# A change to a kernel

A Trainium2 kernel in Tile for eight cores. Each change is traced through the code before it is run; then its result is given, and at the end why.

## The inputs

From the reference program:

~~~python
kernel_name = 'mk_adj_resnorm_d2_adj_r2_ea862b'
~~~

The reference program's inputs, by name, type and shape, before any split over the cores:

~~~text
x: bfloat16 [4096, 256]
adj: bfloat16 [4096, 4096]
L0_gnn_W1: bfloat16 [256, 256]
L0_gnn_b1: bfloat16 [256]
L0_gnn_asrc1: bfloat16 [256]
L0_gnn_adst1: bfloat16 [256]
L0_gnn_W2: bfloat16 [256, 256]
L0_gnn_b2: bfloat16 [256]
L0_gnn_asrc2: bfloat16 [256]
L0_gnn_adst2: bfloat16 [256]
L1_gnn_wq0: bfloat16 [256, 256]
L1_gnn_bq0: bfloat16 [256]
L1_gnn_wk0: bfloat16 [256, 256]
L1_gnn_bk0: bfloat16 [256]
L1_gnn_wv0: bfloat16 [256, 256]
L1_gnn_bv0: bfloat16 [256]
L1_gnn_wres: bfloat16 [256, 256]
L1_gnn_bres: bfloat16 [256]
L1_gnn_wq1: bfloat16 [256, 256]
L1_gnn_bq1: bfloat16 [256]
L1_gnn_wk1: bfloat16 [256, 256]
L1_gnn_bk1: bfloat16 [256]
L1_gnn_wv1: bfloat16 [256, 256]
L1_gnn_bv1: bfloat16 [256]
~~~

## The kernel

This version passes the check below.

~~~python
from contextlib import ExitStack
import concourse.bass as bass
import concourse.tile as tile
from concourse import mybir
BF = mybir.dt.bfloat16
F32 = mybir.dt.float32
ALU = mybir.AluOpType
ACTF = mybir.ActivationFunctionType
AX = mybir.AxisListType
GROUPS = [list(range(8))]
SAFE = 30.0
LATE1, LATE2 = 24, 20
XW = 272
def input_shard_spec():
    return {"adj": (("core_a", "core_b", "hbm"), None)}
def kernel(tc, ins, outs):
    with ExitStack() as es:
        _body(tc, tc.nc, ins, outs[0], es)
def _weave(fg, bg, per):
    bg = iter(bg)
    for _ in fg:
        for _ in range(per):
            f = next(bg, None)
            if f is not None:
                f()
    for f in bg:
        f()
def _body(tc, nc, ins, out, es):
    V, S, G, T = nc.vector, nc.scalar, nc.gpsimd, nc.tensor
    keep = es.enter_context(tc.sbuf_pool(name="keep", bufs=1))
    work = es.enter_context(tc.sbuf_pool(name="work", bufs=2))
    ps_big = es.enter_context(tc.psum_pool(name="ps_big", bufs=4))
    ps_tp = es.enter_context(tc.psum_pool(name="ps_tp", bufs=2))
    ps_mi = es.enter_context(tc.psum_pool(name="ps_mi", bufs=2))
    def K(shape, dt, name):
        return keep.tile(shape, dt, name=name)
    def tp_tile():
        return ps_tp.tile([128, 1024], BF, name="tp")
    def mi_tile():
        return ps_mi.tile([128, 512], F32, name="mi")
    def big_tile():
        return ps_big.tile([128, 512], F32, name="big")
    adjT = K([128, 4, 8, 512], BF, "adjT")
    h1a = [K([128, 8, XW], BF, f"h1a{r}") for r in range(4)]
    ident = K([128, 128], BF, "ident")
    ones = K([128, 128], BF, "ones")
    xown = K([128, 4, 256], BF, "xown")
    h0s = K([128, 4, XW], BF, "h0s")
    x1f = K([128, 4, 256], F32, "x1f")
    h1s = K([128, 4, XW], BF, "h1s")
    x1Ts = K([128, 4, 2, 128], BF, "x1Ts")
    epsc = K([128, 4], F32, "epsc")
    V.memset(epsc[:], -0.5)
    eps5 = K([128, 1], F32, "eps5")
    V.memset(eps5[:], 1e-5)
    eroot = K([128, 1], F32, "eroot")
    pid = nc.sync.partition_id()
    G.memset(ident[:], 0.0)
    G.affine_select(out=ident[:], in_=ident[:], compare_op=ALU.not_equal, fill=1.0, base=0,
                    pattern=[[-1, 128]], channel_multiplier=1)
    G.memset(ones[:], 1.0)
    g_mask = ExitStack()
    gat = g_mask.enter_context(tc.sbuf_pool(name="gat", bufs=1))
    g_x = ExitStack()
    gx = g_x.enter_context(tc.sbuf_pool(name="gx", bufs=1))
    g_st = ExitStack()
    wst = es.enter_context(tc.sbuf_pool(name="wst", bufs=1, side="right"))
    early = g_st.enter_context(tc.sbuf_pool(name="early", bufs=1, side="right"))
    stage = g_st.enter_context(tc.sbuf_pool(name="stage", bufs=4, side="right"))
    defer1 = g_st.enter_context(tc.sbuf_pool(name="defer1", bufs=10, side="right"))
    mask = gat.tile([128, 4, 8, 512], BF, name="mask")
    h0a = [gx.tile([128, 8, XW], BF, name=f"h0a{r}") for r in range(4)]
    def load_bc(name):
        t = early.tile([128, 256], BF, name="bc_" + name)
        nc.sync.dma_start(out=t[:], in_=ins[name][:].partition_broadcast(128))
        return t
    def load_wx(name):
        t = early.tile([128, 2, 258], BF, name="wx_" + name)
        nc.sync.dma_start(out=t[:, :, 0:256], in_=ins[name].rearrange("(c p) d -> p c d", p=128))
        return t
    nc.sync.dma_start(out=xown[:], in_=ins["x"][bass.ds(pid * 512, 512), :].rearrange("(r p) d -> p r d", p=128))
    W1 = load_wx("L0_gnn_W1")
    a1s, a1d, b1b = load_bc("L0_gnn_asrc1"), load_bc("L0_gnn_adst1"), load_bc("L0_gnn_b1")
    stages = []
    def load_adj(R, after=None):
        st = stage.tile([128, 4, 512], BF, name="st")
        d = nc.sync.dma_start(out=st[:],
                              in_=ins["adj"].rearrange("(r p) j -> p r j", p=128)[:, :, R * 512:(R + 1) * 512])
        if after is not None:
            tc.add_manual_dep(d.ins, after.ins.name,
                              mybir.DependencyInfo(mybir.DependencyClass.Sync, mybir.DependencyReason.DATA),
                              reason="the row exchange goes first on the DMA rings")
        stages.append(st)
    load_adj(0)
    adiag = early.tile([128, 4, 128], BF, name="adiag")
    load_adj(1)
    W2 = load_wx("L0_gnn_W2")
    a2s, a2d = load_bc("L0_gnn_asrc2"), load_bc("L0_gnn_adst2")
    b2s = []
    def load_rest(after):
        for R in range(2, 8):
            load_adj(R, after if R == 2 else None)
        for r in range(4):
            nc.sync.dma_start(out=adiag[:, r, :],
                              in_=ins["adj"][r * 128:(r + 1) * 128, bass.ds(pid * 512 + r * 128, 128)])
        b2s.append(load_bc("L0_gnn_b2"))
    wq = [wst.tile([128, 2, 256], BF, name=f"w_wq{i}") for i in range(2)]
    wk = [wst.tile([128, 2, 256], BF, name=f"w_wk{i}") for i in range(2)]
    wv = [wst.tile([128, 2, 256], BF, name=f"w_wv{i}") for i in range(2)]
    wres = wst.tile([128, 2, 256], BF, name="w_wres")
    bqc = [K([128, 2], BF, f"c_bq{i}") for i in range(2)]
    brow = K([128, 3, 256], BF, "brow")
    G.memset(brow[:], 0.0)
    def load_attention_weights():
        for i in range(2):
            for t, w in ((wq, "wq"), (wk, "wk"), (wv, "wv")):
                nc.sync.dma_start(out=t[i][:], in_=ins[f"L1_gnn_{w}{i}"].rearrange("(c p) d -> p c d", p=128))
            nc.sync.dma_start(out=bqc[i][:], in_=ins[f"L1_gnn_bq{i}"].rearrange("(c p) -> p c", p=128),
                              allow_slow_non_contiguous=True)
        nc.sync.dma_start(out=wres[:], in_=ins["L1_gnn_wres"].rearrange("(c p) d -> p c d", p=128))
        for k, name in enumerate(("L1_gnn_bv0", "L1_gnn_bres", "L1_gnn_bv1")):
            nc.sync.dma_start(out=brow[0:1, k, :], in_=ins[name][:].unsqueeze(0))
    def score_vectors(Wm, a_s, a_d, tag):
        wc = K([128, 2, 2], F32, "wc" + tag)
        for c in range(2):
            for k, a in enumerate((a_s, a_d)):
                junk = work.tile([128, 256], F32, name="y4", bufs=5)
                V.scalar_tensor_tensor(out=junk[:], in0=Wm[:, c, 0:256], scalar=1.0, in1=a[:], op0=ALU.mult,
                                       op1=ALU.mult, accum_out=wc[:, c, k:k + 1])
        lo = K([128, 2, 2], BF, "wlo" + tag)
        V.tensor_copy(out=Wm[:, :, 256:258], in_=wc[:])
        V.tensor_tensor(out=lo[:], in0=wc[:], in1=Wm[:, :, 256:258], op=ALU.subtract)
        return lo
    def score_rows(Wm, lo, tag):
        wh = K([128, 2, 2], F32, "wh" + tag)
        wl = K([128, 2, 2], F32, "wl" + tag)
        V.tensor_copy(out=wh[:], in_=Wm[:, :, 256:258])
        V.tensor_copy(out=wl[:], in_=lo[:])
        rep = K([128, 2, 2, 128], BF, "wrep" + tag)
        for k in range(2):
            for c in range(2):
                S.activation(out=rep[:, k, c, :], in_=ones[:], func=ACTF.Copy, scale=(wh if k == 0 else wl)[:, c, 1:2])
        return rep
    def linear(Wm, lo, bb, xT, hs):
        ps = mi_tile()
        for c in range(2):
            T.matmul(ps[:, 0:258], xT[:, c, :], Wm[:, c, :], start=(c == 0), stop=False)
        for c in range(2):
            T.matmul(ps[:, 256:258], xT[:, c, :], lo[:, c, :], start=False, stop=(c == 1))
        V.tensor_tensor(out=hs[:, 0:256], in0=ps[:, 0:256], in1=bb[:], op=ALU.add)
        return V.tensor_copy(out=scores_of(hs), in_=ps[:, 256:258])
    def scores_of(rows):
        return rows[..., 258:262].bitcast(F32)
    def tpose(src):
        tp = tp_tile()
        for c in range(2):
            T.transpose(tp[:, c * 128:(c + 1) * 128], src[:, c * 128:(c + 1) * 128], ident[:])
        return tp[:, 0:256].rearrange("p (c r) -> p c r", c=2)
    def ecopy(eng, out, in_):
        if eng is S:
            S.copy(out=out, in_=in_)
        else:
            eng.tensor_copy(out=out, in_=in_)
    def gather(cc, sem, dst, src):
        i32 = mybir.dt.int32
        inc = cc.remote_dma_broadcast_einops(dst.bitcast(i32), src.bitcast(i32), remote_sem=sem,
                                             repeat="R p f -> S p R f")
        cc.wait_inc(sem, inc, acquire=[dst])
    def flatT(t):
        return t.rearrange("p c i -> p (c i)")
    cc_stack = ExitStack()
    cc = cc_stack.enter_context(tc.collective(
        replica_groups=GROUPS, sems=8, shared_outs=[t[:] for t in h0a + h1a]))
    sems = list(cc.sems)
    def gat_g_tiles(tag):
        return gat.tile([128, 512], BF, name="G" + tag), gat.tile([128, 512], F32, name="sdb" + tag)
    def gat_g(tiles, xT4, rep, a=0, b=4):
        Gt, sdb = tiles
        ps = mi_tile()
        q = slice(a * 128, b * 128)
        n = 0
        for c in range(2):
            for k in range(2):
                T.matmul(ps[:, q], rep[:, k, c, :], xT4[:, a:b, c, :], start=(n == 0), stop=(n == 3))
                n += 1
        S.activation(out=Gt[:, q], in_=ps[:, q], func=ACTF.Exp, scale=0.8)
        return lambda: S.copy(out=sdb[:, q], in_=ps[:, q])
    def adj_block(b, eng=S):
        R, rr = b // 2, b % 2
        tp = tp_tile().rearrange("p (a i) -> p a i", a=2)
        for k in range(2):
            r = rr * 2 + k
            for rt in range(4):
                T.transpose(tp[:, k, rt * 128:(rt + 1) * 128], stages[R][:, rt, r * 128:(r + 1) * 128], ident[:])
        ecopy(eng, adjT[:, rr * 2:rr * 2 + 2, R, :], tp)
    def mask_block(b):
        R, rr = b // 2, b % 2
        V.tensor_scalar(out=mask[:, rr * 2:rr * 2 + 2, R, :], in0=adjT[:, rr * 2:rr * 2 + 2, R, :], scalar1=0.0,
                        scalar2=None, op0=ALU.not_equal)
    g_order = ExitStack()
    g_order.enter_context(tc.manual_schedule())
    G.memset(h0s[:, :, 256:XW], 1.0)
    xoT = early.tile([128, 4, 2, 128], BF, name="xoT")
    for r in range(4):
        ecopy(S, xoT[:, r], tpose(xown[:, r, :]))
    lo1 = score_vectors(W1, a1s, a1d, "1")
    rep1 = score_rows(W1, lo1, "1")
    for r in range(4):
        last = linear(W1, lo1, b1b, xoT[:, r], h0s[:, r, :])
        gather(cc, sems[r], h0a[r][:], h0s[:, r, :])
    load_rest(last)
    load_attention_weights()
    G1, sdb1 = gat_g_tiles("1")
    adj_block(0)
    gat_g((G1, sdb1), xoT, rep1)
    lo2 = score_vectors(W2, a2s, a2d, "2")
    adj0 = K([128, 4], F32, "adj0")
    def own_diagonal():
        for r in range(4):
            junk = work.tile([128, 256], F32, name="y4", bufs=5)
            V.scalar_tensor_tensor(out=junk[:, 0:128], in0=adiag[:, r, :], scalar=1.0, in1=ident[:], op0=ALU.mult,
                                   op1=ALU.mult, accum_out=adj0[:, r:r + 1])
        V.tensor_scalar(out=adj0[:], in0=adj0[:], scalar1=0.0, scalar2=None, op0=ALU.is_equal)
    def gat_diag(sc, tag):
        ug = K([128, 3, 4], F32, "ug" + tag)
        Dg = gat.tile([128, 4, 128], BF, name="Dg" + tag)
        S.activation(out=ug[:, 0, :], in_=sc[:, :, 0], func=ACTF.Exp)
        S.activation(out=ug[:, 1, :], in_=sc[:, :, 0], func=ACTF.Exp, scale=0.2)
        S.activation(out=ug[:, 2, :], in_=sc[:, :, 1], func=ACTF.Exp, scale=0.8)
        yield Dg
        V.tensor_tensor(out=ug[:, 0, :], in0=ug[:, 0, :], in1=ug[:, 2, :], op=ALU.mult)
        V.tensor_tensor(out=ug[:, 0, :], in0=ug[:, 0, :], in1=ug[:, 1, :], op=ALU.max)
        V.tensor_tensor(out=ug[:, 0, :], in0=ug[:, 0, :], in1=adj0[:], op=ALU.mult)
        yield
        for r in range(4):
            S.activation(out=Dg[:, r, :], in_=ident[:], func=ACTF.Copy, scale=ug[:, 0, r:r + 1])
        yield
    def key_max(gmx, ha):
        for r in range(4):
            V.tensor_reduce(out=gmx[:, r:r + 1], in_=scores_of(ha[r]), axis=AX.XY, op=ALU.max, apply_absolute_value=True)
    def key_factors(uv, ha, r):
        s = scores_of(ha[r])
        S.activation(out=uv[:, 0, r, :], in_=s[:, :, 0], func=ACTF.Exp)
        S.activation(out=uv[:, 1, r, :], in_=s[:, :, 0], func=ACTF.Exp, scale=0.2)
        S.mul(out=uv[:, 2, r, :], in_=s[:, :, 0], mul=0.8)
        S.mul(out=uv[:, 3, r, :], in_=s[:, :, 0], mul=0.2)
    def guard(maxes, tag):
        m = K([128, 1], F32, "gm" + tag)
        V.tensor_reduce(out=m[:], in_=maxes, axis=AX.X, op=ALU.max)
        ok = K([128, 1], BF, "gok" + tag)
        V.tensor_scalar(out=ok[:], in0=m[:], scalar1=SAFE, scalar2=None, op0=ALU.is_le)
        yield
        ps = mi_tile()
        T.matmul(ps[:, 0:1], ones[:], ok[:], start=True, stop=True)
        yield
        bad = K([128, 1], mybir.dt.int32, "gbad" + tag)
        S.activation(out=bad[:], in_=ps[:, 0:1], func=ACTF.Copy, scale=-1.0, bias=128.0)
        yield bad
    def true_max_gat(Z, sc, hl, x_own, x_of, lateP):
        a = work.tile([128, 512], F32, name="El", bufs=1)
        sd = work.tile([128, 3, 4], F32, name="slow_s", bufs=1)
        nm = work.tile([128, 3, 4], F32, name="slow_m", bufs=1)
        V.tensor_copy(out=sd[:, 0, :], in_=sc[:, :, 1])
        V.tensor_scalar(out=sd[:, 1, :], in0=sc[:, :, 1], scalar1=0.2, scalar2=None, op0=ALU.mult)
        V.tensor_tensor(out=sd[:, 2, :], in0=sc[:, :, 0], in1=sc[:, :, 1], op=ALU.add)
        V.scalar_tensor_tensor(out=sd[:, 2, :], in0=sd[:, 2, :], scalar=0.2, in1=sd[:, 2, :], op0=ALU.mult, op1=ALU.max)
        V.tensor_scalar(out=nm[:, 0, :], in0=sd[:, 2, :], scalar1=-1.0, scalar2=None, op0=ALU.mult)
        def steps(use):
            with tc.For_i(0, 8) as R:
                bc = mi_tile()
                for r in range(4):
                    for q in range(2):
                        dg = work.tile([128, 128], BF, name="slow_d", bufs=2)
                        V.tensor_scalar(out=dg[:], in0=ident[:], scalar1=hl[q][:, r, bass.ds(R, 1)], scalar2=None,
                                        op0=ALU.mult)
                        T.matmul(bc[:, r * 128:(r + 1) * 128], ones[:], dg[:], start=(q == 0), stop=(q == 1))
                for rt in range(4):
                    S.activation(out=a[:], in_=bc[:], func=ACTF.Identity, bias=sd[:, 1, rt:rt + 1], scale=0.2)
                    V.scalar_tensor_tensor(out=a[:], in0=bc[:], scalar=sd[:, 0, rt:rt + 1], in1=a[:], op0=ALU.add,
                                           op1=ALU.max)
                    tp = tp_tile()
                    for r in range(4):
                        m = work.tile([128, 128], BF, name="slow_d", bufs=2)
                        V.tensor_copy(out=m[:], in_=mask[:, r, bass.ds(R, 1), rt * 128:(rt + 1) * 128]
                                      .rearrange("p a i -> p (a i)"))
                        T.transpose(tp[:, r * 128:(r + 1) * 128], m[:], ident[:])
                    pen = work.tile([128, 512], BF, name="E", bufs=5)
                    V.tensor_scalar(out=pen[:], in0=tp[:, 0:512], scalar1=-1.0, scalar2=1e30, op0=ALU.add, op1=ALU.mult)
                    V.tensor_tensor(out=a[:], in0=a[:], in1=pen[:], op=ALU.add)
                    use(R, rt)
        def row_max(R, rt):
            V.tensor_reduce(out=nm[:, 1, rt:rt + 1], in_=a[:], axis=AX.X, op=ALU.max, negate=True)
            V.tensor_tensor(out=nm[:, 0, rt:rt + 1], in0=nm[:, 0, rt:rt + 1], in1=nm[:, 1, rt:rt + 1], op=ALU.min)
        steps(row_max)
        V.tensor_tensor(out=nm[:, 2, :], in0=sd[:, 2, :], in1=nm[:, 0, :], op=ALU.add)
        S.activation(out=nm[:, 2, :], in_=nm[:, 2, :], func=ACTF.Exp)
        V.tensor_tensor(out=nm[:, 2, :], in0=nm[:, 2, :], in1=adj0[:], op=ALU.mult)
        for P in lateP:
            V.memset(P[:], 0.0)
        for rt in range(4):
            Zr = Z[rt][:, 0:257]
            if rt >= 2 and lateP:
                T.matmul(Zr, ident[:], x_own[:, rt, 0:257], start=False, stop=True)
            dg = work.tile([128, 128], BF, name="slow_d", bufs=2)
            V.tensor_scalar(out=dg[:], in0=ident[:], scalar1=nm[:, 2, rt:rt + 1], scalar2=None, op0=ALU.mult)
            T.matmul(Zr, dg[:], x_own[:, rt, 0:257], start=True, stop=False)
        def add_keys(R, rt):
            P = work.tile([128, 512], BF, name="E", bufs=5)
            S.activation(out=P[:], in_=a[:], func=ACTF.Exp, bias=nm[:, 0, rt:rt + 1], scale=1.0)
            tp = tp_tile()
            for r in range(4):
                T.transpose(tp[:, r * 128:(r + 1) * 128], P[:, r * 128:(r + 1) * 128], ident[:])
            PT = work.tile([128, 8, 128], BF, name="PT", bufs=3)
            V.tensor_copy(out=PT[:, 0:4, :], in_=tp[:, 0:512].rearrange("p (k i) -> p k i", k=4))
            for r in range(4):
                T.matmul(Z[rt][:, 0:257], PT[:, r, :], x_of(r, R), start=False, stop=False)
        steps(add_keys)
        zero = work.tile([128, 128], BF, name="slow_d", bufs=2)
        V.memset(zero[:], 0.0)
        for rt in range(2 if lateP else 4):
            T.matmul(Z[rt][:, 0:257], zero[:], x_own[:, rt, 0:257], start=False, stop=True)
    def edge_exp(Gt, sdb, uv, r, R, on_act):
        E = work.tile([128, 512], BF, name="Ex", bufs=2) if on_act else work.tile([128, 512], BF, name="E", bufs=5)
        col = [uv[:, k, r, R:R + 1] for k in range(4)]
        if on_act:
            t = work.tile([128, 512], F32, name="El", bufs=1)
            S.activation(out=t[:], in_=sdb[:], func=ACTF.Relu, bias=col[2], scale=0.8)
            S.activation(out=E[:], in_=t[:], func=ACTF.Exp, bias=col[3])
        else:
            V.tensor_scalar(out=E[:], in0=Gt[:], scalar1=col[0], scalar2=col[1], op0=ALU.mult, op1=ALU.max)
        return E
    def edge_mask(E, r, R, P, on_pool):
        (G if on_pool else V).tensor_tensor(out=P[:], in0=E[:], in1=mask[:, r, R, :], op=ALU.mult)
        return P
    def edge_mm(Z, P, rts, x, first, last):
        for rt in rts:
            T.matmul(Z[rt][:, 0:257], P[:, rt * 128:(rt + 1) * 128], x, start=first, stop=last)
    def z_tiles():
        return [big_tile() for _ in range(4)]
    def z_self(Z, Dg, xo):
        for r in range(4):
            T.matmul(Z[r][:, 0:257], Dg[:, r, :], xo[:, r, 0:257], start=False, stop=False)
    def gat_main(order, Z, Gt, sdb, uv, ha, new_p, act_tile, pool_tile, late_from, hooks):
        late, lateP, Es, Ps = [], [], {}, {}
        def mm(n):
            r, R = order[n]
            x, P = ha[r][:, R, 0:257], Ps.pop(n)
            first, last = n == mms[0], n == mms[-1]
            edge_mm(Z, P, range(4) if n < late_from else (0, 1), x, first, last)
            if n >= late_from:
                lateP.append(P)
                late.append(lambda: edge_mm(Z, P, (2, 3), x, first, last))
        late_keys = ha is h1a
        def mask_tile(n):
            if 0 <= n < 32:
                r, R = order[n]
                Ps[n] = edge_mask(Es.pop(n), r, R, new_p(n), pool_tile(n))
        mms = sorted(range(32), key=lambda n: n + (2.5 if act_tile(n) else 1.5 if pool_tile(n) else 0))
        todo = list(mms)
        for t in range(len(order) + 5):
            for f in hooks.get(t, ()):
                f()
            early_mask = t < 6 and not late_keys
            if early_mask:
                mask_tile(t - 1)
            for n, on_act in ([(k, True) for k in range(3)] if t == 0 else []) + [(t, False), (t + 3, True)]:
                if n < 32 and act_tile(n) == on_act:
                    r, R = order[n]
                    Es[n] = edge_exp(Gt, sdb, uv, r, R, on_act)
            if not early_mask:
                mask_tile(t - 1)
            if t >= 3 and todo and (t < 32 or todo[0] < 30):
                mm(todo.pop(0))
        while todo:
            mm(todo.pop(0))
        return late, lateP
    sc1, sc2 = scores_of(h0s), scores_of(h1s)
    uv1 = K([128, 4, 4, 8], F32, "uv1")
    gmx1 = K([128, 4], F32, "gmx1")
    uv2 = K([128, 4, 4, 8], F32, "uv2")
    gmx2 = K([128, 4], F32, "gmx2")
    Z = z_tiles()
    order1 = [(r, R) for r in range(4) for R in range(2)] + [(r, R) for R in range(2, 8) for r in range(4)]
    bads = {}
    def set_bad(check, tag):
        bads[tag] = next(check)
    def load_bad(tag):
        bads[tag] = nc.values_load(bads[tag][0:1, 0:1], min_val=0, max_val=128)
    hooks = {t: [] for t in range(40)}
    mask_block(0)
    key_factors(uv1, h0a, 0)
    adj_block(2)
    adj_block(1)
    hooks[17].append(own_diagonal)
    hooks[12].append(lambda: key_max(gmx1, h0a))
    hooks[2].append(lambda: mask_block(2))
    hooks[3].append(lambda: mask_block(1))
    for r in range(1, 4):
        hooks[(0, 0, 2, 4)[r]].append(lambda r=r: key_factors(uv1, h0a, r))
    for b in range(3, 16):
        t = 1 if b == 3 else 7 + (b - 4) * 14 // 10
        hooks[t].append(lambda b=b: adj_block(b))
        hooks[min(t + 3, 2 * b + 1)].append(lambda b=b: mask_block(b))
    Dg1, rep2 = [], []
    diag1 = gat_diag(sc1, "1")
    hooks[16].append(lambda: Dg1.append(next(diag1)))
    hooks[18].append(lambda: next(diag1))
    hooks[20].append(lambda: next(diag1))
    hooks[24].append(lambda: z_self(Z, Dg1[0], h0s))
    check1 = guard(gmx1[:], "1")
    hooks[18].append(lambda: next(check1))
    hooks[20].append(lambda: next(check1))
    hooks[22].append(lambda: set_bad(check1, "1"))
    hooks[30].append(lambda: load_bad("1"))
    hooks[29].append(lambda: rep2.append(score_rows(W2, lo2, "2")))
    group = []
    def new_p1(n):
        if n < LATE1:
            return defer1.tile([128, 512], BF, name="Pm")
        if (n - LATE1) % 4 == 0:
            group.append(stage.tile([128, 4, 512], BF, name="st"))
        return group[-1][:, (n - LATE1) % 4, :]
    late1, lateP1 = gat_main(order1, Z, G1, sdb1, uv1, h0a, new_p1, lambda n: False,
                              lambda n: n < 29 and n % 2 == 1, LATE1, hooks)
    rep2 = rep2[0]
    g_order.close()
    def split_scores(src):
        hb = work.tile([128, 8], BF, name="slow_b", bufs=1)
        hl = [work.tile([128, 4, 8], F32, name=f"slow_h{q}", bufs=1) for q in range(2)]
        for r in range(4):
            V.tensor_copy(out=hb[:], in_=src(r))
            V.tensor_copy(out=hl[0][:, r, :], in_=hb[:])
            V.tensor_tensor(out=hl[1][:, r, :], in0=src(r), in1=hl[0][:, r, :], op=ALU.subtract)
        return hl
    with tc.If(bads["1"]):
        true_max_gat(Z, sc1, split_scores(lambda r: scores_of(h0a[r])[:, :, 0]), h0s,
                     lambda r, R: h0a[r][:, bass.ds(R, 1), 0:257].rearrange("p a d -> p (a d)"), lateP1)
    h1T = K([128, 4, 2, 128], BF, "h1T")
    G.memset(h1s[:, :, 256:XW], 1.0)
    G2, sdb2 = gat_g_tiles("2")
    def send_h1(r):
        linear(W2, lo2, b2s[0], h1T[:, r], h1s[:, r, :])
        gather(cc, sems[4 + r], h1a[r][:], h1s[:, r, :])
    def epilogue1(late):
        rl = work.tile([128, 4], F32, name="rl", bufs=2)
        hs = [work.tile([128, 256], BF, name="Zn4", bufs=4) for _ in range(4)]
        late = iter(late)
        def pick(n):
            for _ in range(n):
                f = next(late, None)
                if f is not None:
                    f()
        def norms(a):
            for r in (a, a + 1):
                V.reciprocal(out=rl[:, r:r + 1], in_=Z[r][:, 256:257])
            S.activation(out=hs[a][:], in_=Z[a][:, 0:256], func=ACTF.Relu, scale=rl[:, a:a + 1])
            V.tensor_scalar(out=hs[a + 1][:], in0=Z[a + 1][:, 0:256], scalar1=rl[:, a + 1:a + 2], scalar2=0.0,
                            op0=ALU.mult, op1=ALU.max)
        norms(0)
        pick(3)
        ecopy(V, h1T[:, 0], tpose(hs[0]))
        ecopy(S, h1T[:, 1], tpose(hs[1]))
        send_h1(0)
        for f in late:
            f()
        norms(2)
        send_h1(1)
        sd0 = gat_g((G2, sdb2), h1T, rep2, 0, 2)
        ecopy(V, h1T[:, 2], tpose(hs[2]))
        ecopy(V, h1T[:, 3], tpose(hs[3]))
        sd1 = gat_g((G2, sdb2), h1T, rep2, 2, 4)
        key_factors(uv2, h1a, 0)
        sd0()
        sd1()
    A, qb, bvb = [], [], []
    wvT = [K([128, 2, 512], BF, "wvT0"), K([128, 2, 256], BF, "wvT1")]
    def transposed_w(w, dst):
        tp = tp_tile()
        for ci in range(2):
            for co in range(2):
                T.transpose(tp[:, (ci * 2 + co) * 128:(ci * 2 + co + 1) * 128], w[:, co, ci * 128:(ci + 1) * 128], ident[:])
        S.copy(out=dst, in_=tp[:, 0:512].rearrange("p (c o) -> p c o", c=2))
    def prep(i):
        At = K([128, 2, 256], BF, f"A{i}")
        A.append(At)
        for c in range(2):
            ps = mi_tile()
            for o in range(2):
                T.matmul(ps[:, 0:256], wq[i][:, o, c * 128:(c + 1) * 128], wk[i][:, o, :], start=(o == 0),
                         stop=(o == 1))
            S.mul(out=At[:, c, :], in_=ps[:, 0:256], mul=1.0 / 16.0)
            yield
        q = K([128, 2], F32, f"qb{i}")
        qb.append(q)
        ps = mi_tile()
        for c in range(2):
            for o in range(2):
                T.matmul(ps[:, c:c + 1], wk[i][:, o, c * 128:(c + 1) * 128], bqc[i][:, o:o + 1], start=(o == 0),
                         stop=(o == 1))
        S.mul(out=q[:], in_=ps[:, 0:2], mul=1.0 / 16.0)
        yield
        n = 512 if i == 0 else 256
        b = K([128, n], F32, f"bvb{i}")
        ps = mi_tile()
        T.matmul(ps[:, 0:n], ones[:], brow[:].rearrange("p k d -> p (k d)")[:, i * 512:i * 512 + n], start=True, stop=True)
        S.copy(out=b[:], in_=ps[:, 0:n])
        bvb.append(b)
        yield
        transposed_w(wv[i], wvT[i][:, :, 0:256])
        yield
        if i == 0:
            transposed_w(wres, wvT[0][:, :, 256:512])
            yield
    g_order = ExitStack()
    g_order.enter_context(tc.manual_schedule())
    steps, steps1 = prep(0), prep(1)
    epilogue1(late1)
    x1a = x1Ta = None
    def next_exchange():
        nonlocal cc, sems, x1a, x1Ta
        cc_stack.close()
        g_st.close()
        x1p = es.enter_context(tc.sbuf_pool(name="x1p", bufs=1, side="right", reuse_waits="tile"))
        x1a = [x1p.tile([128, 8, 256], BF, name=f"x1a{r}") for r in range(4)]
        x1Ta = [x1p.tile([128, 8, 2, 128], BF, name=f"x1Ta{r}") for r in range(4)]
        cc = cc_stack.enter_context(tc.collective(
            replica_groups=GROUPS, sems=8, shared_outs=[t[:] for t in x1a + x1Ta]))
        sems = list(cc.sems)
    g_x.close()
    g_d2 = ExitStack()
    defer2 = g_d2.enter_context(tc.sbuf_pool(name="defer2", bufs=19, reuse_waits="tile"))
    Z2 = z_tiles()
    hooks = {t: [] for t in range(40)}
    for r in range(1, 4):
        hooks[(0, 3, 8, 13)[r]].append(lambda r=r: key_factors(uv2, h1a, r))
    hooks[2].append(lambda: send_h1(2))
    hooks[4].append(lambda: send_h1(3))
    Dg2 = []
    diag2 = gat_diag(sc2, "2")
    hooks[7].append(lambda: Dg2.append(next(diag2)))
    hooks[9].append(lambda: next(diag2))
    hooks[12].append(lambda: next(diag2))
    hooks[17].append(lambda: z_self(Z2, Dg2[0], h1s))
    for t in range(8, 22, 2):
        hooks[t].append(lambda: next(steps, None))
    hooks[28].append(next_exchange)
    check2 = guard(gmx2[:], "2")
    hooks[20].append(lambda: key_max(gmx2, h1a))
    hooks[24].append(lambda: next(check2))
    hooks[26].append(lambda: next(check2))
    hooks[29].append(lambda: set_bad(check2, "2"))
    hooks[32].append(lambda: load_bad("2"))
    late2, lateP2 = gat_main([(r, R) for r in range(4) for R in range(8)], Z2, G2, sdb2, uv2, h1a,
                              lambda n: defer2.tile([128, 512], BF, name="Pm"), lambda n: n % 5 == 2,
                              lambda n: n < 29 and n % 5 in (2, 4), LATE2, hooks)
    for _ in steps:
        pass
    g_order.close()
    with tc.If(bads["2"]):
        true_max_gat(Z2, sc2, split_scores(lambda r: scores_of(h1a[r])[:, :, 0]), h1s,
                     lambda r, R: h1a[r][:, bass.ds(R, 1), 0:257].rearrange("p a d -> p (a d)"), lateP2)
    def rstd(rs, mv, k):
        V.tensor_scalar(out=rs[:, 0, k:k + 1], in0=mv, scalar1=1e-5, scalar2=None, op0=ALU.add)
        G.tensor_tensor(out=rs[:, 1, k:k + 1], in0=rs[:, 0, k:k + 1], in1=epsc[:, 0:1], op=ALU.pow)
    def make_q(i, xTr, q, eng=None):
        ps = mi_tile()
        for o in range(2):
            for c in range(2):
                T.matmul(ps[:, o * 128:(o + 1) * 128], A[i][:, c, o * 128:(o + 1) * 128], xTr[:, c, :],
                         start=(c == 0), stop=(c == 1))
        for o in range(2):
            if eng is S:
                S.activation(out=q[:, o, :], in_=ps[:, o * 128:(o + 1) * 128], func=ACTF.Identity, bias=qb[i][:, o:o + 1])
            else:
                V.tensor_scalar(out=q[:, o, :], in0=ps[:, o * 128:(o + 1) * 128], scalar1=qb[i][:, o:o + 1],
                                scalar2=None, op0=ALU.add)
    def mean_rstd(y, mv, k):
        st = work.tile([128, 6], F32, name="bst", bufs=4)
        V.bn_stats(out=st[:], in_=y)
        V.bn_aggr(out=mv[:, k, :], in_=st[:])
    g_order = ExitStack()
    g_order.enter_context(tc.manual_schedule())
    qT0 = K([128, 4, 2, 128], BF, "qT0")
    res = K([128, 4, 256], F32, "res")
    v1s = h1s
    x2Ts = x1Ts
    def e2_rows(b):
        rl = work.tile([128, 4], F32, name="rl", bufs=2)
        mv = work.tile([128, 4, 2], F32, name="bmv")
        rs = work.tile([128, 2, 4], F32, name="brs")
        ys = [work.tile([128, 256], F32, name="y4", bufs=5) for _ in range(2)]
        for k in range(2):
            V.reciprocal(out=rl[:, k:k + 1], in_=Z2[b * 2 + k][:, 256:257])
            S.activation(out=ys[k][:], in_=Z2[b * 2 + k][:, 0:256], func=ACTF.Relu, scale=rl[:, k:k + 1])
        yield
        for k in range(2):
            V.tensor_tensor(out=ys[k][:], in0=ys[k][:], in1=xown[:, b * 2 + k, :], op=ALU.add)
            mean_rstd(ys[k][:], mv, k)
            rstd(rs, mv[:, k, 1:2], k)
        yield
        xs = []
        for k in range(2):
            x = work.tile([128, 256], BF, name="Zn4", bufs=4)
            V.tensor_scalar(out=x[:], in0=ys[k][:], scalar1=mv[:, k, 0:1], scalar2=rs[:, 1, k:k + 1], op0=ALU.subtract,
                            op1=ALU.mult)
            xs.append(x)
        yield
        for k in range(2):
            r = b * 2 + k
            ecopy(V, x1Ts[:, r], tpose(xs[k]))
            gather(cc, sems[r], x1Ta[r].rearrange("p R c i -> p R (c i)"), flatT(x1Ts[:, r]))
        yield
        for k in range(2):
            r = b * 2 + k
            make_q(0, x1Ts[:, r], qT0[:, r], S)
            yield
        for k in range(2):
            r = b * 2 + k
            ps = mi_tile()
            for c in range(2):
                T.matmul(ps[:, 0:256], x1Ts[:, r, c, :], wvT[0][:, c, 0:256], start=(c == 0), stop=(c == 1))
            V.tensor_tensor(out=v1s[:, r, 0:256], in0=ps[:, 0:256], in1=bvb[0][:, 0:256], op=ALU.add)
            gather(cc, sems[4 + r], x1a[r][:], v1s[:, r, 0:256])
            yield
        for k in range(2):
            G.tensor_scalar(out=x1f[:, b * 2 + k, :], in0=ys[k][:], scalar1=mv[:, k, 0:1], scalar2=rs[:, 1, k:k + 1],
                            op0=ALU.subtract, op1=ALU.mult)
        yield
    def residual(r):
        ps = mi_tile()
        T.matmul(ps[:, 0:256], ones[:], brow[:, 1, :], start=True, stop=False)
        for c in range(2):
            T.matmul(ps[:, 0:256], x1Ts[:, r, c, :], wvT[0][:, c, 256:512], start=False, stop=(c == 1))
        S.copy(out=res[:, r, :], in_=ps[:, 0:256])
    e01, e23 = e2_rows(0), e2_rows(1)
    def run(gen, n):
        for _ in range(n):
            next(gen, None)
    run(e01, 3)
    for f in late2:
        f()
    run(e23, 1)
    run(e01, 3)
    run(e23, 1)
    g_d2.close()
    g_mask.close()
    att = es.enter_context(tc.sbuf_pool(name="att", bufs=1, reuse_waits="tile"))
    x2a = [t[:, :, 0:256] for t in h1a]
    x2Ta = [att.tile([128, 8, 2, 128], BF, name=f"x2Ta{r}") for r in range(4)]
    x2f = att.tile([128, 4, 256], F32, name="x2f")
    qT1, outs_s, v2s = h1T, xown, h0s
    def switch_exchange(n, tiles):
        nonlocal cc, sems
        cc_stack.close()
        cc = cc_stack.enter_context(tc.collective(replica_groups=GROUPS, sems=n, shared_outs=[t[:] for t in tiles]))
        sems = list(cc.sems)
    LAYERS = ((qT0, x1Ta, x1a), (qT1, x2Ta, x2a))
    Ps, stats, Zps = {}, {}, {}
    def scores(i, rt, r):
        qT, xT, _ = LAYERS[i]
        if (i, rt) not in Ps:
            Ps[i, rt] = att.tile([128, 4, 1024], BF, name="P", bufs=4)
            stats[i, rt] = work.tile([128, 2, 8], F32, name="stat", bufs=4)
        P, st = Ps[i, rt], stats[i, rt]
        tiles = []
        for h in range(2):
            ps = big_tile()
            for c in range(2):
                T.matmul(ps[:], qT[:, rt, c, :], xT[r][:, h * 4:(h + 1) * 4, c, :], start=(c == 0), stop=(c == 1))
            tiles.append(ps)
        yield
        for h, ps in enumerate(tiles):
            k = r * 2 + h
            V.tensor_reduce(out=st[:, 0, k:k + 1], in_=ps[:], axis=AX.X, op=ALU.max, negate=True)
            S.activation(out=P[:, r, h * 512:(h + 1) * 512], in_=ps[:], func=ACTF.Exp, bias=st[:, 0, k:k + 1], scale=1.0,
                         accum_out=st[:, 1, k:k + 1])
    nms = {}
    def row_max(i, rt):
        st = stats[i, rt]
        nm = nms[i, rt] = work.tile([128, 12], F32, name="nm", bufs=4)
        V.tensor_reduce(out=nm[:, 0:1], in_=st[:, 0, :], axis=AX.X, op=ALU.min)
        S.activation(out=nm[:, 1:9], in_=st[:, 0, :], func=ACTF.Exp, bias=nm[:, 0:1], scale=-1.0)
    def normalise(i, rt):
        P, st, nm = Ps[i, rt], stats[i, rt], nms[i, rt]
        junk = work.tile([128, 8], F32, name="junk4")
        V.scalar_tensor_tensor(out=junk[:], in0=nm[:, 1:9], scalar=1.0, in1=st[:, 1, :], op0=ALU.mult, op1=ALU.mult,
                               accum_out=nm[:, 9:10])
        V.reciprocal(out=nm[:, 10:11], in_=nm[:, 9:10])
        f = work.tile([128, 8], F32, name="fac", bufs=4)
        V.tensor_scalar(out=f[:], in0=nm[:, 1:9], scalar1=nm[:, 10:11], scalar2=None, op0=ALU.mult)
        for k in range(8):
            Ph = P[:, k // 2, (k % 2) * 512:(k % 2 + 1) * 512]
            if k < ((4, 2, 2, 2), (4, 3, 3, 4))[i][rt]:
                V.tensor_scalar(out=Ph, in0=Ph, scalar1=f[:, k:k + 1], scalar2=None, op0=ALU.mult)
            else:
                G.tensor_scalar(out=Ph, in0=Ph, scalar1=f[:, k:k + 1], scalar2=1.0, op0=ALU.mult, op1=ALU.mult)
    PTs = {}
    def turn(i, rt, r):
        tp = tp_tile()
        for R in range(8):
            T.transpose(tp[:, R * 128:(R + 1) * 128], Ps[i, rt][:, r, R * 128:(R + 1) * 128], ident[:])
        PT = work.tile([128, 8, 128], BF, name="PT", bufs=3)
        V.tensor_tensor(out=PT[:], in0=tp.rearrange("p (R i) -> p R i", R=8),
                        in1=adjT[:, r, :, rt * 128:(rt + 1) * 128], op=ALU.add)
        PTs[i, rt, r] = PT
    def mix(i, rt, r):
        xa = LAYERS[i][2]
        if r == 0:
            Zps[i, rt] = mi_tile()
        PT = PTs.pop((i, rt, r))
        for R in range(8):
            T.matmul(Zps[i, rt][:, 0:256], PT[:, R, :], xa[r][:, R, 0:256], start=(r == 0 and R == 0),
                     stop=(r == 3 and R == 7))
    def finish0(rt):
        Zp = Zps.pop((0, rt))
        V.scalar_tensor_tensor(out=x2f[:, rt, :], in0=Zp[:, 0:256], scalar=0.0, in1=res[:, rt, :], op0=ALU.max,
                               op1=ALU.add)
        x = work.tile([128, 256], BF, name="Zn4", bufs=4)
        S.copy(out=x[:], in_=x2f[:, rt, :])
        yield
        ecopy(V, x2Ts[:, rt], tpose(x))
        gather(cc, sems[rt], x2Ta[rt].rearrange("p R c i -> p R (c i)"), flatT(x2Ts[:, rt]))
        yield
        make_q(1, x2Ts[:, rt], qT1[:, rt])
        yield
        ps = mi_tile()
        for c in range(2):
            T.matmul(ps[:, 0:256], x2Ts[:, rt, c, :], wvT[1][:, c, :], start=(c == 0), stop=(c == 1))
        V.tensor_tensor(out=v2s[:, rt, 0:256], in0=ps[:, 0:256], in1=bvb[1][:], op=ALU.add)
        gather(cc, sems[4 + rt], x2a[rt], v2s[:, rt, 0:256])
        G.tensor_tensor(out=x2f[:, rt, :], in0=x2f[:, rt, :], in1=x1f[:, rt, :], op=ALU.add)
        yield
    def finish1(rt):
        Zp = Zps.pop((1, rt))
        x3 = work.tile([128, 256], F32, name="y4", bufs=5)
        V.scalar_tensor_tensor(out=x3[:], in0=Zp[:, 0:256], scalar=0.0, in1=x2f[:, rt, :], op0=ALU.max, op1=ALU.add)
        mv = work.tile([128, 4, 2], F32, name="bmv")
        rs = work.tile([128, 2, 4], F32, name="brs")
        mean_rstd(x3[:], mv, 0)
        S.activation(out=rs[:, 0, 0:1], in_=mv[:, 0, 1:2], func=ACTF.Sqrt, bias=eps5[:])
        V.reciprocal(out=rs[:, 1, 0:1], in_=rs[:, 0, 0:1])
        yield
        V.tensor_scalar(out=outs_s[:, rt, :], in0=x3[:], scalar1=mv[:, 0, 0:1], scalar2=rs[:, 1, 0:1],
                        op0=ALU.subtract, op1=ALU.mult)
        parts = ((0, 128),) if rt < 3 else ((0, 64), (64, 128))
        for k, (a, b) in enumerate(parts):
            gather(cc, sems[rt + k], x1a[rt][a:b], outs_s[a:b, rt, :])
            nc.sync.dma_start(out=out.rearrange("(R r p) d -> r p R d", r=4, p=128)[rt][a:b], in_=x1a[rt][a:b])
        yield
    units = [[(0, 0), (1, 0), (0, 1), (1, 1), (0, 2), (0, 3), (1, 2), (1, 3)]
             + [(rt, r) for rt in (2, 3) for r in range(4)],
             [(0, 0), (1, 0), (0, 1), (1, 1), (2, 0), (2, 1), (0, 2), (1, 2), (2, 2), (3, 0), (0, 3), (1, 3), (3, 1),
              (3, 2), (2, 3), (3, 3)]]
    pend, seen, fins = [], [], []
    begun = []
    def begin_s(i):
        u = units[i].pop(0)
        begun.append((u, scores(i, *u)))
        next(begun[-1][1])
    def run_pend():
        for f in pend:
            f()
        pend.clear()
    def emit_s(i, hold=False):
        if not units[i] and not begun:
            return
        if not begun:
            begin_s(i)
        (rt, r), g = begun.pop(0)
        next(g, None)
        if not hold:
            run_pend()
        seen.append((i, rt))
        if seen.count((i, rt)) == 4:
            row_max(i, rt)
            pend.append(lambda: normalise(i, rt))
    def step():
        while fins and next(fins[0], 0) == 0:
            fins.pop(0)
    def slot(i, u, n):
        if u == 0:
            begin_s(n[0])
        ready = len(pend)
        if u < 16:
            turn(i, u // 4, u % 4)
        for k in n:
            emit_s(k, True)
        step()
        if u > 0:
            mix(i, (u - 1) // 4, (u - 1) % 4)
            if u % 4 == 0:
                fins.append((finish0, finish1)[i](u // 4 - 1))
                step()
        if i == 1:
            ready = 1 if u in (0, 5, 7) else 0
        for f in pend[:ready]:
            f()
        del pend[:ready]
    residual(0)
    begin_s(0)
    begin_s(0)
    emit_s(0)
    run(e23, 2)
    run(e23, 1)
    emit_s(0)
    run(e23, 1)
    emit_s(0)
    run(e01, 2)
    emit_s(0)
    run(e01, 1)
    emit_s(0)
    run(e23, 1)
    emit_s(0)
    run(e23, 1)
    emit_s(0)
    run(e23, 1)
    next(steps1)
    emit_s(0)
    ahead = {8: [1], 11: [1], 12: [1], 13: [1], 15: [1], 16: [1]}
    for u in range(17):
        if u == 4:
            switch_exchange(8, h1a + x2Ta)
        if u < 4:
            next(steps1)
        if u in (8, 9, 13):
            residual((0, 8, 9, 13).index(u))
        slot(0, u, [0] if u < 8 else ahead.get(u, []))
    run_pend()
    for _ in range(6):
        emit_s(1)
        step()
    while fins:
        step()
    for u in range(17):
        if u == 4:
            switch_exchange(5, x1a)
        slot(1, u, [1] if units[1] else [])
        if u == 3:
            S.activation(out=eroot[:], in_=eps5[:], func=ACTF.Sqrt)
    while fins:
        step()
    g_order.close()
    cc_stack.close()
~~~

## The check

Each version is built for the chip and then run in the instruction-level simulator with its race detector on. The run must end, and the outputs must be finite and agree with the reference within bounds. A version can fail by a data race, a semaphore race, a deadlock, NaN or inf, wrong values, a read of memory that it has not written, or a refusal by the build. The simulator fills memory that was never written with NaN and refuses most reads of bytes that still belong to an earlier tile. Tile gives a tile its slot at its first write; tiles of one tag take their slots in the order in which the code first writes them, while other ready work may be reordered; a deadlock over slots is found when the kernel is built. The race detector takes semaphore waits and drains, with what follows from them, as order. Queue order serves between TensorE's matmuls and transposes, except in the row-tile case below; on another engine it does not order a compute instruction's write after an earlier compute instruction's read, whatever the distance. It also counts as data races, when nothing orders them, two engines on one PSUM bank and 32-partition quadrant, reads included; two matmuls from different row tiles of one tiling mode into one bank and quadrant; and two Pool instructions in which different Q7 cores both read or both write the same 16 partitions, the cores being counted from each operand's start partition. A wait on an engine's compute instruction covers its earlier compute instructions. Most reads of SBUF or PSUM bytes last written under another tensor's name are refused, padding included.

## Change 1, to the kernel above

~~~diff
--- before.py
+++ after.py
@@ -55,6 +55,13 @@
     V.memset(eps5[:], 1e-5)
     eroot = K([128, 1], F32, "eroot")
     pid = nc.sync.partition_id()
+    busy = adjT[:, 3, 7, :]
+    V.memset(busy, 0.0)
+    def warm(ps, n, N=512):
+        for _ in range(n):
+            T.matmul(ps[:, 0:N], busy[:, 0:128], busy[:, 0:N], start=True, stop=True)
+    idle = big_tile()
+    warm(idle, 7)
     G.memset(ident[:], 0.0)
     G.affine_select(out=ident[:], in_=ident[:], compare_op=ALU.not_equal, fill=1.0, base=0,
                     pattern=[[-1, 128]], channel_multiplier=1)
@@ -94,12 +101,12 @@
     load_adj(0)
     adiag = early.tile([128, 4, 128], BF, name="adiag")
     load_adj(1)
-    W2 = load_wx("L0_gnn_W2")
-    a2s, a2d = load_bc("L0_gnn_asrc2"), load_bc("L0_gnn_adst2")
-    b2s = []
+    W2s, b2s = [], []
     def load_rest(after):
         for R in range(2, 8):
             load_adj(R, after if R == 2 else None)
+            if R == 4:
+                W2s.extend((load_wx("L0_gnn_W2"), load_bc("L0_gnn_asrc2"), load_bc("L0_gnn_adst2")))
         for r in range(4):
             nc.sync.dma_start(out=adiag[:, r, :],
                               in_=ins["adj"][r * 128:(r + 1) * 128, bass.ds(pid * 512 + r * 128, 128)])
@@ -141,10 +148,14 @@
             for c in range(2):
                 S.activation(out=rep[:, k, c, :], in_=ones[:], func=ACTF.Copy, scale=(wh if k == 0 else wl)[:, c, 1:2])
         return rep
-    def linear(Wm, lo, bb, xT, hs):
-        ps = mi_tile()
-        for c in range(2):
-            T.matmul(ps[:, 0:258], xT[:, c, :], Wm[:, c, :], start=(c == 0), stop=False)
+    def linear(Wm, lo, bb, xT, hs, ps=None):
+        if ps is None:
+            ps = mi_tile()
+            for c in range(2):
+                T.matmul(ps[:, 0:258], xT[:, c, :], Wm[:, c, :], start=(c == 0), stop=False)
+        else:
+            for c in range(2):
+                T.matmul(ps[:, 256:258], xT[:, c, :], Wm[:, c, 256:258], start=(c == 0), stop=False)
         for c in range(2):
             T.matmul(ps[:, 256:258], xT[:, c, :], lo[:, c, :], start=False, stop=(c == 1))
         V.tensor_tensor(out=hs[:, 0:256], in0=ps[:, 0:256], in1=bb[:], op=ALU.add)
@@ -204,16 +215,22 @@
     for r in range(4):
         ecopy(S, xoT[:, r], tpose(xown[:, r, :]))
     lo1 = score_vectors(W1, a1s, a1d, "1")
+    feats = []
+    for r in range(2):
+        feats.append(mi_tile())
+        for c in range(2):
+            T.matmul(feats[r][:, 0:256], xoT[:, r, c, :], W1[:, c, 0:256], start=(c == 0), stop=(c == 1))
+    warm(idle, 2)
     rep1 = score_rows(W1, lo1, "1")
     for r in range(4):
-        last = linear(W1, lo1, b1b, xoT[:, r], h0s[:, r, :])
+        last = linear(W1, lo1, b1b, xoT[:, r], h0s[:, r, :], feats[r] if r < 2 else None)
         gather(cc, sems[r], h0a[r][:], h0s[:, r, :])
     load_rest(last)
     load_attention_weights()
     G1, sdb1 = gat_g_tiles("1")
     adj_block(0)
     gat_g((G1, sdb1), xoT, rep1)
-    lo2 = score_vectors(W2, a2s, a2d, "2")
+    W2, lo2s = W2s[0], []
     adj0 = K([128, 4], F32, "adj0")
     def own_diagonal():
         for r in range(4):
@@ -319,18 +336,19 @@
         V.memset(zero[:], 0.0)
         for rt in range(2 if lateP else 4):
             T.matmul(Z[rt][:, 0:257], zero[:], x_own[:, rt, 0:257], start=False, stop=True)
-    def edge_exp(Gt, sdb, uv, r, R, on_act):
-        E = work.tile([128, 512], BF, name="Ex", bufs=2) if on_act else work.tile([128, 512], BF, name="E", bufs=5)
+    def edge_exp(Gt, sdb, uv, r, R, on_act, E=None, q=slice(0, 512)):
+        if E is None:
+            E = work.tile([128, 512], BF, name="Ex", bufs=2) if on_act else work.tile([128, 512], BF, name="E", bufs=5)
         col = [uv[:, k, r, R:R + 1] for k in range(4)]
         if on_act:
             t = work.tile([128, 512], F32, name="El", bufs=1)
             S.activation(out=t[:], in_=sdb[:], func=ACTF.Relu, bias=col[2], scale=0.8)
             S.activation(out=E[:], in_=t[:], func=ACTF.Exp, bias=col[3])
         else:
-            V.tensor_scalar(out=E[:], in0=Gt[:], scalar1=col[0], scalar2=col[1], op0=ALU.mult, op1=ALU.max)
+            V.tensor_scalar(out=E[:, q], in0=Gt[:, q], scalar1=col[0], scalar2=col[1], op0=ALU.mult, op1=ALU.max)
         return E
-    def edge_mask(E, r, R, P, on_pool):
-        (G if on_pool else V).tensor_tensor(out=P[:], in0=E[:], in1=mask[:, r, R, :], op=ALU.mult)
+    def edge_mask(E, r, R, P, on_pool, q=slice(0, 512)):
+        (G if on_pool else V).tensor_tensor(out=P[:, q], in0=E[:, q], in1=mask[:, r, R, q], op=ALU.mult)
         return P
     def edge_mm(Z, P, rts, x, first, last):
         for rt in rts:
@@ -340,13 +358,13 @@
     def z_self(Z, Dg, xo):
         for r in range(4):
             T.matmul(Z[r][:, 0:257], Dg[:, r, :], xo[:, r, 0:257], start=False, stop=False)
-    def gat_main(order, Z, Gt, sdb, uv, ha, new_p, act_tile, pool_tile, late_from, hooks):
+    def gat_main(order, Z, Gt, sdb, uv, ha, new_p, act_tile, pool_tile, late_from, hooks, halves=0):
         late, lateP, Es, Ps = [], [], {}, {}
         def mm(n):
             r, R = order[n]
             x, P = ha[r][:, R, 0:257], Ps.pop(n)
             first, last = n == mms[0], n == mms[-1]
-            edge_mm(Z, P, range(4) if n < late_from else (0, 1), x, first, last)
+            edge_mm(Z, P, (2, 3) if n < halves else range(4) if n < late_from else (0, 1), x, first, last)
             if n >= late_from:
                 lateP.append(P)
                 late.append(lambda: edge_mm(Z, P, (2, 3), x, first, last))
@@ -354,9 +372,18 @@
         def mask_tile(n):
             if 0 <= n < 32:
                 r, R = order[n]
-                Ps[n] = edge_mask(Es.pop(n), r, R, new_p(n), pool_tile(n))
+                if n < halves:
+                    edge_mask(Es.pop(n), r, R, Ps[n], False, hi)
+                else:
+                    Ps[n] = edge_mask(Es.pop(n), r, R, new_p(n), pool_tile(n))
         mms = sorted(range(32), key=lambda n: n + (2.5 if act_tile(n) else 1.5 if pool_tile(n) else 0))
         todo = list(mms)
+        lo, hi = slice(0, 256), slice(256, 512)
+        for n in range(halves):
+            r, R = order[n]
+            Es[n] = edge_exp(Gt, sdb, uv, r, R, False, None, lo)
+            Ps[n] = edge_mask(Es[n], r, R, new_p(n), False, lo)
+            edge_mm(Z, Ps[n], (0, 1), ha[r][:, R, 0:257], n == mms[0], False)
         for t in range(len(order) + 5):
             for f in hooks.get(t, ()):
                 f()
@@ -366,7 +393,7 @@
             for n, on_act in ([(k, True) for k in range(3)] if t == 0 else []) + [(t, False), (t + 3, True)]:
                 if n < 32 and act_tile(n) == on_act:
                     r, R = order[n]
-                    Es[n] = edge_exp(Gt, sdb, uv, r, R, on_act)
+                    Es[n] = edge_exp(Gt, sdb, uv, r, R, on_act, Es.get(n), hi if n < halves else slice(0, 512))
             if not early_mask:
                 mask_tile(t - 1)
             if t >= 3 and todo and (t < 32 or todo[0] < 30):
@@ -412,7 +439,8 @@
     hooks[20].append(lambda: next(check1))
     hooks[22].append(lambda: set_bad(check1, "1"))
     hooks[30].append(lambda: load_bad("1"))
-    hooks[29].append(lambda: rep2.append(score_rows(W2, lo2, "2")))
+    hooks[22].append(lambda: lo2s.append(score_vectors(*W2s, "2")))
+    hooks[29].append(lambda: rep2.append(score_rows(W2, lo2s[0], "2")))
     group = []
     def new_p1(n):
         if n < LATE1:
@@ -439,7 +467,7 @@
     G.memset(h1s[:, :, 256:XW], 1.0)
     G2, sdb2 = gat_g_tiles("2")
     def send_h1(r):
-        linear(W2, lo2, b2s[0], h1T[:, r], h1s[:, r, :])
+        linear(W2, lo2s[0], b2s[0], h1T[:, r], h1s[:, r, :])
         gather(cc, sems[4 + r], h1a[r][:], h1s[:, r, :])
     def epilogue1(late):
         rl = work.tile([128, 4], F32, name="rl", bufs=2)
@@ -468,8 +496,10 @@
         sd0 = gat_g((G2, sdb2), h1T, rep2, 0, 2)
         ecopy(V, h1T[:, 2], tpose(hs[2]))
         ecopy(V, h1T[:, 3], tpose(hs[3]))
+        warm(Z[0], 2)
+        key_factors(uv2, h1a, 0)
         sd1 = gat_g((G2, sdb2), h1T, rep2, 2, 4)
-        key_factors(uv2, h1a, 0)
+        warm(Z[0], 1)
         sd0()
         sd1()
     A, qb, bvb = [], [], []
@@ -552,7 +582,7 @@
     hooks[32].append(lambda: load_bad("2"))
     late2, lateP2 = gat_main([(r, R) for r in range(4) for R in range(8)], Z2, G2, sdb2, uv2, h1a,
                               lambda n: defer2.tile([128, 512], BF, name="Pm"), lambda n: n % 5 == 2,
-                              lambda n: n < 29 and n % 5 in (2, 4), LATE2, hooks)
+                              lambda n: n < 29 and n % 5 in (2, 4), LATE2, hooks, 2)
     for _ in steps:
         pass
     g_order.close()
~~~

### Trace

1. Hunks in order.
- `busy = adjT[:, 3, 7, :]` is zeroed on VectorE. `idle = big_tile()` takes a `big` bank, and `warm` issues matmuls into it.
- The W2, `asrc2` and `adst2` loads move inside `load_rest`, after `load_adj(4)`. The list is `W2s`.
- `linear` takes an optional `ps`. With it, only columns 256:258 are added.
- `feats` takes two `mi` tiles with the 0:256 products for r = 0, 1. Then `warm(idle, 2)`.
- `lo2` becomes `lo2s`, filled at hook 22 and read at hook 29 and in `send_h1`.
- `edge_exp`, `edge_mask` and `gat_main` get column slices and `halves`; layer 2 passes 2. Tags: `E` (5), `Pm` (19), Z2 banks.
- The end of `epilogue1` gains `warm(Z[0], ..)`, and `key_factors(uv2, h1a, 0)` moves up.

2. Are the `busy` bytes written before the first matmul reads them? `V.memset(busy, 0.0)` covers 512 bf16 columns on 128 partitions. `warm` reads columns 0:128 as stationary and 0:512 as moving, all under the name `adjT`. The output is 512 fp32, exactly 2 KiB, one bank. Operands are SBUF bf16 and the output is PSUM, which is legal. Later `adj_block(15)` writes `adjT[:, 2:4, 7, :]` on ScalarE. This is a cross-engine write after the memset and after the reads, within one tile, so Tile puts waits there. No reader of real adjacency in that block precedes `adj_block(15)`: `mask_block(15)` runs at its hook min(22+3, 31) = 25, after the copy at 22.

3. Do the `big` slots run out? The tag has 4 banks. `idle` holds one, with last access `warm(idle, 2)` before the first `linear`. Z's four tiles are first written in `gat_main`; three take the free banks and the fourth waits for `idle`'s release, whose accessors are all earlier TensorE matmuls. Nothing in `idle`'s path waits on Z, so no cycle forms.

4. `feats` and `mi` (2 banks): `feats[0]` and `feats[1]` take both. `score_rows` uses no PSUM. `linear` r=0 and r=1 reuse them; r=2 calls `mi_tile()` and waits for VectorE's two reads of `feats[0]`, which are already issued. r=3 waits for `feats[1]` likewise.

5. Does the second `start` in a bank spoil columns 0:256? In the new branch, c=0 on `ps[:, 256:258]` has start=True, clearing the bits of the whole bank. The Trainium skill's PSUM page states that the clear touches bits and not data, and that untouched bytes stay readable by VectorE. No matmul afterwards touches 0:256. On 256:258 the c=0 matmul sets the bits; c=1 and the two `lo` matmuls add. The sum is Wm[256:258] plus `lo`, as before. The 0:256 group has its own start on c=0 and accumulates on c=1. Values match.

6. W2's new place. Who writes it before `score_vectors(*W2s, "2")`? `W2s.extend((load_wx(..), load_bc(..), load_bc(..)))` gives Wm, a_s, a_d in argument order. `load_rest(last)` runs before `W2 = W2s[0]`, so the list is full. Columns 256:258 of W2 are written by `V.tensor_copy` in `score_vectors` before `lo`, `score_rows` or `linear` reads them.

7. Can the sync queue lock? `stage` has 4 slots: R = 0..3 fill them. `load_adj(4)` waits for `adj_block(0)` and `(1)`, both issued before `gat_main`; the W2 DMAs follow it. Then R=5 needs blocks 2, 3 (block 3 at t=1), R=6 needs 4, 5 (t=7, 8), R=7 needs 6, 7 (t=9, 11). W2 is wanted only at t=22. None of those blocks needs W2. `own_diagonal` at 17 needs `adiag`, behind R=7, and that is satisfied after t=11. No loop.

8. Hook order: 22 fills `lo2s`, 29 reads `lo2s[0]`, and `send_h1` comes after `gat_main`. `y4` has 5 buffers and every junk tile is written once, so it frees at once. The `early` pool closes at layer 2's hook 28, after the last `send_h1` at hook 4.

9. `gat_main` with halves=0 (layer 1): `Es.get(n)` is None, `n < 0` is false, so slices are 0:512 and tiles are allocated as before. `hi` is bound before any `mask_tile` call.

10. halves=2 (layer 2), first trips. order[0]=(0,0), order[1]=(0,1). Keys: 0→0, 1→1, 2→4.5, so mms[0]=0; tiles 0 and 1 are neither ACT nor Pool. Pre-loop n=0: E columns 0:256, P columns 0:256, matmuls into Z2[0], Z2[1] with start=True; n=1 with start=False. At t=0, `Es.get(0)` gives the same E and `hi` is written; t=1 does E1 hi, then `mask_tile(0)` multiplies hi into Ps[0]; t=2 does `mask_tile(1)`. At t=3 `mm(0)` uses rts (2, 3), columns 256:512, start=True on Z2[2], Z2[3]. At t=4 `mm(1)` adds. Each row tile thus gets every key once. No half is read unwritten.

11. Middle and last: tile 2 is ACT at t=0 with `Es.get(2)` None, so an `Ex` tile of full width. n ≥ 20 runs (0, 1) and defers (2, 3). mms[-1] is 31 (27 has key 29.5). `z_self` at hook 17 uses start=False, after Z2[2..3] started at t=3. Good.

12. Is the first half's input ready? G2 columns 0:256 come from `gat_g(.., 0, 2)`, uv2 from `key_factors`, both before. `h1a[0]` was acquired by `cc.wait_inc`. Does moving `key_factors` up block ScalarE across cores? It waits for every core's `send_h1(0)`, whose inputs (h1T[:,0], linear) are all earlier on every core and need no later ScalarE work.

13. `mi` at that point: `linear(1)` frees through VectorE, `gat_g(0,2)` is held to `sd0()`, `gat_g(2,4)` takes `linear(1)`'s bank. `sd0` follows on ScalarE without another `mi_tile`. It fits.

14. `warm(Z[0], ..)` overwrites Z[0] after `norms(0)` has read it on VectorE and ScalarE; these are cross-engine write-after-reads on one tile, which Tile serialises by bank. `busy` then holds real adjacency. Can the products become inf? `turn` adds adjT straight onto the attention weights, so it must be moderate, and sums of 128 squares stay finite. The Z2 tile that takes Z[0]'s bank waits for Z[0]'s release after the last warm. `late` matmuls touch only Z[2], Z[3].

15. `Pm` slots: P0 and P1 are first written in code order ahead of the rest, and release at `mm(0)`, `mm(1)`; at most 12 late plus a few live, under 19. `E`: E0 and E1 live early, 2 of 5.

16. Weighing: no fault found on any traced path. The riskiest access is VectorE reading `feats` columns 0:256 after a second start in the same bank; the skill's rule that only bits are cleared closes it. Next riskiest is the half-tile split, closed by `edge_mm(Z, P, (2, 3) if n < halves else ...)`. The forecast is that this version passes.

Verdict before the run: it passes the check (chance of passing: 88 in 100).

### Result

The version passed the check.

## Why change 1 passed

A near version was refused by the build:

~~~text
ValueError: Not enough space for pool "defer2" with 19 kb per partition, max_allocated=0 in MemoryType.SB. There was 18.75 kb per partition left
Pool allocated at kernel.py:670
~~~

From that version to this one:

~~~diff
--- before.py
+++ after.py
@@ -56,6 +56,6 @@
     eroot = K([128, 1], F32, "eroot")
     pid = nc.sync.partition_id()
-    busy = K([128, 512], BF, "busy")
-    V.memset(busy[:], 0.0)
+    busy = adjT[:, 3, 7, :]
+    V.memset(busy, 0.0)
     def warm(ps, n, N=512):
         for _ in range(n):
~~~

The change needs a zeroed [128, 512] bf16 operand for its warm-up matmuls, and SBUF is nearly full. `busy = adjT[:, 3, 7, :]` borrows bytes that `adjT` already owns, so no tile is added to `keep`. No other hunk declares a new SBUF tile: the W2 loads keep their `early` tiles, and the halves reuse `E` and `Pm`.

In the near version `busy = K([128, 512], BF, "busy")` adds 512 × 2 = 1024 bytes per partition to `keep`, whose pool stays open to the end. `defer2` asks 19 × 512 × 2 = 19 KiB. The message reports 18.75 kb left, 0.25 kb short. Without the extra tile the pool fits, as the build of this version shows; by the same arithmetic 19.75 kb is left. The rule is the message's: a pool must fit in the space per partition that is left.

Borrowing the bytes is sound. `V.memset(busy, 0.0)` writes them before the first `warm`. `adj_block(15)`, at hook 22, overwrites them with adjacency, and `mask_block(15)` reads at hook 25. The accesses go through one tile, so Tile orders them. The later `warm(Z[0], ...)` multiplies adjacency, but `norms(0)` has already read `Z[0]` and nothing reads the product.

The trace in hindsight. The forecast was right. Steps 2 and 14 carry the borrowed bytes: memset first, adjacency later, results of `warm` unread. Hooks 22 and 25, the stage order, mms[-1] = 31 and the 12 deferred tiles all recount.

What is missing is space. No step notes that placing `busy` inside `adjT` avoids 1024 bytes per partition, or that `defer2` has less than 1 KiB to spare. Step 15 counts `Pm` slots but not their 19 KiB.

Step 14's finiteness rests on a guess about the size of adjacency values. Nothing reads those products, so finite outputs alone do not test it. The result also settles, for the simulator, the second `start` in the `feats` banks and, for the build, the `mi` and `big` slot orders.

To carry over. When a change adds an on-chip operand to a kernel whose pools nearly fill SBUF, check whether it takes new bytes or a view of an existing tile. For a view, check that the memset precedes its reads and the tile's real writes precede its real readers.
